# A change to a kernel

A Trainium2 kernel in raw Bass. Each change is traced through the code before it is run; then its result is given, and at the end why.

## The inputs

From the reference program:

~~~python
kernel_name = 'mk_xattn_ffn_d4_seqx_r8_213d5e'
~~~

The reference program's inputs, by name, type and shape:

~~~text
x: float32 [32, 64, 128]
ctx_1024: float32 [32, 64, 128]
mask_SxS2_ff0: float32 [64, 64]
L0_xattn_Lx: float32 [16, 128, 64]
L0_xattn_Ly: float32 [16, 128, 64]
L0_xattn_Lo: float32 [1, 16, 1, 64]
L0_xattn_Tx: float32 [16, 128, 64]
L0_xattn_Ty: float32 [16, 128, 64]
L0_xattn_To0: float32 [1, 16, 1, 64]
L0_xattn_To1: float32 [1, 1, 128]
L0_ffn_Wqkv: float32 [6, 128, 3072]
L0_ffn_q_scale: float32 [6, 64]
L0_ffn_k_scale: float32 [6, 64]
L0_ffn_Wo: float32 [6, 1024, 128]
L0_ffn_ln_g: float32 [6, 128]
L0_ffn_ln_b: float32 [6, 128]
L0_ffn_W1: float32 [6, 128, 682]
L0_ffn_b1: float32 [6, 682]
L0_ffn_W2: float32 [6, 341, 128]
L0_ffn_b2: float32 [6, 128]
L1_xattn_w_q: float32 [128, 128]
L1_xattn_b_q: float32 [128]
L1_xattn_w_k: float32 [128, 128]
L1_xattn_b_k: float32 [128]
L1_xattn_w_v: float32 [128, 128]
L1_xattn_b_v: float32 [128]
L1_xattn_w_out: float32 [128, 128]
L1_xattn_b_out: float32 [128]
L1_ffn_weight: float8_e4m3fn [128, 128]
L1_ffn_weight_scale: float32 []
L1_ffn_bias: float32 [128]
L2_xattn_Wq: float32 [128, 128]
L2_xattn_Wk: float32 [128, 128]
L2_xattn_Wv: float32 [128, 128]
L2_xattn_Wo: float32 [128, 128]
L2_xattn_bo: float32 [128]
L2_ffn_Wfc_s: float32 [128, 512]
L2_ffn_bfc_s: float32 [512]
L2_ffn_Wproj_s: float32 [512, 128]
L2_ffn_bproj_s: float32 [128]
L2_ffn_Wr: float32 [128, 8]
L2_ffn_Wfc: float32 [8, 128, 512]
L2_ffn_bfc: float32 [8, 512]
L2_ffn_Wproj: float32 [8, 512, 128]
L2_ffn_bproj: float32 [8, 128]
L3_xattn_Wq: float32 [128, 128]
L3_xattn_bq: float32 [128]
L3_xattn_Wk: float32 [128, 128]
L3_xattn_bk: float32 [128]
L3_xattn_Wv: float32 [128, 128]
L3_xattn_bv: float32 [128]
L3_xattn_Wo: float32 [128, 128]
L3_xattn_bo: float32 [128]
L3_ffn_Wp: float32 [128, 128]
L3_ffn_sim_matrix: float32 [8, 128]
L3_ffn_temperature: float32 []
L3_ffn_W1: float32 [8, 128, 512]
L3_ffn_b1: float32 [8, 512]
L3_ffn_W2: float32 [8, 512, 128]
L3_ffn_b2: float32 [8, 128]
~~~

## The kernel

This version passes the check below. Parts that the changes do not touch are left out, as marked.

~~~python
from contextlib import ExitStack
import numpy as np
import concourse.bass as bass
from concourse import mybir
F32 = mybir.dt.float32
BF16 = mybir.dt.bfloat16
I32 = mybir.dt.int32
ALU = mybir.AluOpType
ACT = mybir.ActivationFunctionType
AX = mybir.AxisListType
P = 128
SEQ = 64
TILES = 16
HEADS, HD = 16, 64
PAIRS = HEADS // 2
DEPTH = 6
# ... lines 17 to 23 left out
def build(nc, a, out):
    ctx = ExitStack()
    with ctx:
# ... lines 27 to 32 left out
        def sem(name, first=0):
# ... lines 34 to 46 left out
        k.stats = sb("stats", [P, 2, 6])
        k.mv = sb("mv", [P, 2, 2])
        k.rstd = sb("rstd", [P, 2, 1])
        k.normed = sb("normed", [P, 2, P])
# ... lines 51 to 54 left out
        k.logit = sb("logit", [P, 2, HEADS, SEQ])
        k.prob = sb("prob", [P, 2, HEADS, SEQ])
        k.probT = sb("probT", [P, PAIRS, P])
        k.oT = sb("oT", [P, PAIRS, P])
        k.top = sb("top", [P, 2, HEADS])
        k.den = sb("den", [P, 2, HEADS])
        k.rden = sb("rden", [P, 2, HEADS])
        k.w0 = pb("w0", [P, 1024])
        k.w1 = pb("w1", [P, 1024])
        k.w2 = pb("w2", [P, 1024])
        k.pt = pb("pt", [P, 512])
        k.py = pb("py", [P, 512])
# ... lines 67 to 102 left out
        k.s_cols = sb("s_cols", [P, 3, 3])
# ... lines 104 to 107 left out
        k.s_rows = sb("s_rows", [P, P])
        k.s_oT = sb("s_oT", [P, P])
# ... lines 110 to 168 left out
        k.s_psum = sem("s_psum", PHANTOM)
        k.masked = sem("masked", PHANTOM)
        k.top_ready = sem("top_ready", PHANTOM)
        k.shifted = sem("shifted", PHANTOM)
# ... lines 173 to 176 left out
        k.pT_psum = sem("pT_psum", PHANTOM)
        k.pT_ready = sem("pT_ready", PHANTOM)
        k.o_psum = sem("o_psum", PHANTOM)
        k.oT_ready = sem("oT_ready", PHANTOM)
        k.y_psum = sem("y_psum", PHANTOM)
        k.updated = sem("updated", PHANTOM)
        k.ctx_loaded = [sem("ctx_even"), sem("ctx_odd")]
        k.norm = Names()
        k.norm.stat = sem("norm_stat", PHANTOM)
        k.norm.mv = sem("norm_mv", PHANTOM)
        k.norm.eps = sem("norm_eps", PHANTOM)
        k.norm.rstd = sem("norm_rstd", PHANTOM)
        k.norm.normed = sem("norm_normed", PHANTOM)
# ... lines 190 to 239 left out
        k.d.s_psum = sem("small_s_psum", PHANTOM)
        k.d.top = sem("small_top", PHANTOM)
        k.d.shifted = sem("small_shifted", PHANTOM)
        k.d.exp = sem("small_exp", PHANTOM)
        k.d.den = sem("small_den", PHANTOM)
        k.d.rden = sem("small_rden", PHANTOM)
        k.d.pT_psum = sem("small_pT_psum", PHANTOM)
        k.d.pT_ready = sem("small_pT_ready", PHANTOM)
        k.d.o_psum = sem("small_o_psum", PHANTOM)
        k.d.rows = sem("small_rows", PHANTOM)
        k.d.o_turned = sem("small_o_turned", PHANTOM)
        k.d.oT_ready = sem("small_oT_ready", PHANTOM)
        k.d.y_psum = sem("small_y_psum", PHANTOM)
        k.d.updated = sem("small_updated", PHANTOM)
# ... lines 254 to 267 left out
        for n in (2, 3):
# ... lines 269 to 272 left out
            e.logits = sem(f"experts{n}_logits")
            e.below = sem(f"experts{n}_below")
            e.exp = sem(f"experts{n}_exp")
# ... lines 276 to 303 left out
        def _(sp):
            sync_program(nc, sp, k, a, out)
        @block.tensor
        def _(pe):
            tensor_program(nc, pe, k)
        @block.scalar
        def _(act):
            scalar_program(nc, act, k)
        @block.vector
        def _(dve):
            vector_program(nc, dve, k)
        @block.gpsimd
        def _(pool):
# ... lines 317 to 319 left out
def steps(eng, first, step):
    with eng.Fori(1, TILES - 2, 2) as t:
        step(first + t, 1, t)
        step(first + t + 1, 0, t + 1)
    step(first + (TILES - 1), 1, TILES - 1)
def tile(ap, t):
    return ap[:, t, :] if isinstance(t, int) else ap[:, bass.ds(t, 1), :].rearrange("p a n -> p (a n)")
def cross0_tensor(pe, k, first):
    def front(T, s):
        pe.wait_ge(k.norm.normed, T + 1)
        pe.wait_ge(k.xT_ready, T)
        pe.transpose(k.pt[:, 0:P], k.normed[:, s, :], k.ident[:, :]).then_inc(k.xT_psum, 1)
        pe.wait_ge(k.xT_ready, T + 1)
        pe.wait_ge(k.oT_ready, T - 1)
        for h in range(PAIRS):
            mm = pe.matmul(k.w0[:, h * P:(h + 1) * P], k.a_ly[:, h * P:(h + 1) * P], k.xT[:, s, :],
                           start=True, stop=True)
        mm.then_inc(k.q_psum, 1)
        pe.wait_ge(k.ctx_loaded[s], 8 * (T - s - first) + 16)
        pe.wait_ge(k.masked, T)
        for h in range(PAIRS):
            mm = pe.matmul(k.w1[:, h * P:(h + 1) * P], k.a_lx[:, h * P:(h + 1) * P], k.ctxT[:, s, :],
                           start=True, stop=True)
        mm.then_inc(k.k_psum, 1)
        pe.wait_ge(k.pT_ready, T - 1)
        for b in range(2):
            for p in range(2):
                mm = pe.matmul(k.w2[64 * p:64 * p + 64, 512 * b:512 * b + 512],
                               k.ctxT[:, s, 64 * b:64 * b + 64], k.a_tx[:, p, :], start=True, stop=True)
        mm.then_inc(k.v_psum, 1)
    def step(T, s, t):
        front(T, s)
        attend_tail_tensor(pe, k, T - 1, 1 - s, k.a_ty, k.a_to1, k.qT_ready)
        wait_apart(pe, k, k.qT_ready, T + 1)
        pe.wait_ge(k.kT_ready, T + 1)
        scores_tensor(pe, k, s)
# ... lines 356 to 361 left out
def wait_apart(eng, k, s, value):
    if not isinstance(value, int):
        eng.to_reg(value)
    eng.wait_ge(k.consts, 5)
    eng.wait_ge(s, value)
# ... lines 367 to 370 left out
def scores_tensor(pe, k, s):
# ... lines 372 to 378 left out
    mm.then_inc(k.s_psum, 1)
def attend_tail_tensor(pe, k, T, s, w_out, b_out, w0_free, ahead=1):
    pe.wait_ge(k.prob_ready, T + 1)
    pe.wait_ge(k.v_ready, T + 1 + ahead)
    for h in range(PAIRS):
        mm = pe.transpose(k.w2[:, h * P:(h + 1) * P], k.prob[:, s, 2 * h:2 * h + 2, :].rearrange("p a m -> p (a m)"), k.ident[:, :])
    mm.then_inc(k.pT_psum, 1)
    wait_apart(pe, k, k.pT_ready, T + 1)
    pe.wait_ge(w0_free, T + 1 + ahead)
# ... lines 388 to 394 left out
    mm.then_inc(k.o_psum, 1)
    pe.wait_ge(k.oT_ready, T + 1)
    pe.wait_ge(k.updated, T)
# ... lines 398 to 402 left out
    mm.then_inc(k.y_psum, 1)
def cross0_scalar(act, k, first):
    def front(T, s):
        act.wait_ge(k.xT_psum, T + 1)
        act.copy(k.xT[:, s, :], k.pt[:, 0:P]).then_inc(k.xT_ready, 1)
    def fill(T, s):
        act.wait_ge(k.k_psum, T + 1)
        act.copy(k.kT[:, s, :, :], k.w1[:, :]).then_inc(k.kT_ready, 1)
        act.wait_ge(k.v_psum, T + 1)
        act.copy(k.v2[:, s, :, :], k.w2[:, :]).then_inc(k.v_ready, 1)
    def step(T, s, t):
        front(T, s)
        exp_scalar(act, k, T - 1, 1 - s, 0.125)
        fill(T, s)
        probT_scalar(act, k, T - 1)
# ... lines 418 to 422 left out
def exp_scalar(act, k, T, s, scale):
    act.wait_ge(k.shifted, T + 1)
    act.activation(k.prob[:, s, :, :], k.logit[:, s, :, :], ACT.Exp, scale=scale).then_inc(k.exp_ready, 1)
def probT_scalar(act, k, T):
    act.wait_ge(k.pT_psum, T + 1)
    act.wait_ge(k.o_psum, T)
    act.copy(k.probT[:, :, :], k.w2[:, :]).then_inc(k.pT_ready, 1)
def softmax_shift_vector(dve, k, T, s, mask):
    dve.wait_ge(k.s_psum, T + 1)
    flat = k.logit[:, s, :, :]
    dve.tensor_tensor(flat.rearrange("p (h a) m -> p a h m", a=2),
                      k.w1[:, :].rearrange("p (a h m) -> p a h m", a=2, m=SEQ),
                      mask[:, None, None, :].broadcast_to([P, 2, PAIRS, SEQ]), ALU.add).then_inc(k.masked, 1)
    dve.wait_ge(k.masked, T + 1)
    dve.tensor_reduce(k.top[:, s, :], flat, AX.X, ALU.max).then_inc(k.top_ready, 1)
    dve.wait_ge(k.top_ready, T + 1)
    dve.tensor_tensor(flat, flat, k.top[:, s, :, None].broadcast_to([P, HEADS, SEQ]),
                      ALU.subtract).then_inc(k.shifted, 1)
def softmax_sum_vector(dve, k, T, s):
    dve.wait_ge(k.exp_ready, T + 1)
    dve.tensor_reduce(k.den[:, s, :], k.prob[:, s, :, :], AX.X,
                      ALU.add).then_inc(k.den_ready, 1)
    dve.wait_ge(k.den_ready, T + 1)
    dve.reciprocal(k.rden[:, s, :], k.den[:, s, :]).then_inc(k.rden_ready, 1)
def softmax_scale_gpsimd(pool, k, T, s):
    pool.wait_ge(k.rden_ready, T + 1)
    flat = k.prob[:, s, :, :]
    pool.tensor_tensor(flat, flat, k.rden[:, s, :, None].broadcast_to([P, HEADS, SEQ]),
                       ALU.mult).then_inc(k.prob_ready, 1)
def stats_vector(dve, k, n, T, s, rows):
    dve.bn_stats(k.stats[:, s, :], rows).then_inc(n.stat, 1)
    wait_apart(dve, k, n.stat, T + 1)
    dve.bn_aggr(k.mv[:, s, :], k.stats[:, s, :]).then_inc(n.mv, 1)
def normalise_vector(dve, k, n, T, s, rows, to):
    dve.wait_ge(n.rstd, T + 1)
    return dve.tensor_scalar(to, rows, k.mv[:, s, 0:1], k.rstd[:, s, :], ALU.subtract, ALU.mult)
def rstd_gpsimd(pool, k, n, T, s):
    pool.wait_ge(n.mv, T + 1)
    pool.tensor_tensor(k.rstd[:, s, :], k.mv[:, s, 1:2], k.eps[:, 0:1], ALU.add).then_inc(n.eps, 1)
    pool.wait_ge(n.eps, T + 1)
    pool.tensor_tensor(k.rstd[:, s, :], k.rstd[:, s, :], k.power[:, 0:1], ALU.pow).then_inc(n.rstd, 1)
def cross0_vector(dve, k, first):
    def norm(T, s, t):
        rows = tile(k.x, t)
        stats_vector(dve, k, k.norm, T, s, rows)
        dve.wait_ge(k.xT_psum, T - 1)
        normalise_vector(dve, k, k.norm, T, s, rows, k.normed[:, s, :]).then_inc(k.norm.normed, 1)
    def q_bias(T, s):
        dve.wait_ge(k.q_psum, T + 1)
        dve.tensor_tensor(k.qT[:, s, :, :], k.w0[:, :].rearrange("p (h n) -> p h n", n=P),
                          k.a_lo[:, :, None].broadcast_to([P, PAIRS, P]), ALU.add).then_inc(k.qT_ready, 1)
    def tail(T, t):
        dve.wait_ge(k.o_psum, T + 1)
        dve.wait_ge(k.y_psum, T)
        dve.tensor_tensor(k.oT[:, :, :], k.w0[:, :].rearrange("p (h n) -> p h n", n=P),
                          k.a_to0[:, :, None].broadcast_to([P, PAIRS, P]), ALU.add).then_inc(k.oT_ready, 1)
        dve.wait_ge(k.y_psum, T + 1)
        dve.tensor_tensor(tile(k.x, t), tile(k.x, t), k.py[:, 0:P], ALU.add).then_inc(k.updated, 1)
    def step(T, s, t):
        norm(T, s, t)
        softmax_shift_vector(dve, k, T - 1, 1 - s, k.a_mask)
        q_bias(T, s)
        softmax_sum_vector(dve, k, T - 1, 1 - s)
        tail(T - 1, t - 1)
# ... lines 487 to 489 left out
    last = first + TILES - 1
# ... lines 491 to 493 left out
def cross0_gpsimd(pool, k, first):
    def step(T, s, t):
        rstd_gpsimd(pool, k, k.norm, T, s)
        softmax_scale_gpsimd(pool, k, T - 1, 1 - s)
# ... lines 498 to 500 left out
def fresh_vector(dve, k, n):
# ... lines 502 to 508 left out
    for t in range(TILES):
        last = dve.tensor_scalar(k.y[:, t, :], k.x[:, t, :], k.mv4[:, t, 0:1], k.rstd4[:, t:t + 1],
                                 ALU.subtract, ALU.mult)
    last.then_inc(k.all_normed, 1)
def fresh_gpsimd(pool, k, n):
    pool.wait_ge(k.all_mv, n)
    pool.tensor_tensor(k.rstd4[:, :], k.mv4[:, :, 1], k.eps[:, 0:1].broadcast_to([P, TILES]),
                       ALU.add).then_inc(k.all_eps, 1)
# ... lines 517 to 520 left out
def local_steps(eng, first, step):
    def single(i):
        step(first + i, i % 2, i, [0 <= i + n < TILES for n in (2, 1, 0, -1, -2, -3)])
# ... lines 524 to 531 left out
def local_tensor(pe, k, first):
    def step(T, s, t, has):
        _, after, this, before, before2, before3 = has
# ... lines 535 to 544 left out
        if before:
            if before3:
                wait_apart(pe, k, k.oT_ready, T - 2)
# ... lines 548 to 557 left out
        if this:
            if before2:
                pe.wait_ge(k.shifted, T - 1)
# ... lines 561 to 566 left out
        if before3:
            pe.wait_ge(k.oT_ready, T - 2)
            pe.wait_ge(k.updated, T - 3)
# ... lines 570 to 580 left out
        if before2:
# ... lines 582 to 587 left out
            mm.then_inc(k.pT_psum, 1)
        if before:
            if this:
                pe.wait_ge(k.k_turned, T + 1)
            else:
                pe.wait_ge(k.shifted, T - 1)
# ... lines 594 to 598 left out
        if before2:
            wait_apart(pe, k, k.pT_ready, T - 1)
# ... lines 601 to 608 left out
            mm.then_inc(k.o_psum, 1)
        if before3:
            rows(range(PAIRS // 2, PAIRS)).then_inc(k.y_psum, 1)
        if before:
# ... lines 613 to 627 left out
            mm.then_inc(k.s_psum, 1)
    def rows(pairs):
        for h in pairs:
            mm = pe.matmul(k.py[:, 0:P], k.oT[:, h, :], k.b_wo[:, h, :], start=(h == 0), stop=(h == PAIRS - 1))
        return mm
# ... lines 633 to 640 left out
def local_scalar(act, k, first, qfirst):
    def copy_y(T, s, t):
        act.copy(k.ytile[:, s, :], tile(k.y, t)).then_inc(k.y_copied, 1)
    def shift(T, s):
        act.wait_ge(k.xT_psum, T + 1)
        act.copy(k.sT[0:64, s, :], k.pt[0:64, 0:P])
        act.copy(k.sT[64:P, s, :].rearrange("p (b n) -> p b n", b=2)[:, :, 1:SEQ],
                 k.pt[64:P, 0:P].rearrange("p (b n) -> p b n", b=2)[:, :, 0:SEQ - 1]).then_inc(k.half_shifted, 1)
    def step(T, s, t, has):
        after2, after, this, before, before2, _ = has
        if before2:
            for half, (shifted, ready) in enumerate(((k.low_shifted, k.low_exp), (k.shifted, k.exp_ready))):
                heads = slice(8 * half, 8 * half + 8)
                act.wait_ge(shifted, T - 1)
                act.activation(k.prob[:, s, heads, :], k.logit[:, s, heads, :], ACT.Exp, scale=8.0).then_inc(ready, 1)
        if this:
            act.wait_ge(k.q_psum, T + 1)
            act.wait_ge(k.q_norm2, T)
            act.activation(k.sq[:, 0, :, :], k.w0[:, :], ACT.Square).then_inc(k.q_squared, 1)
        if this:
            act.wait_ge(k.k_psum, T + 1)
            act.wait_ge(k.k_norm2, T)
            act.activation(k.sq[:, 1, :, :], k.w1[:, :], ACT.Square).then_inc(k.k_squared, 1)
        if before:
            act.wait_ge(k.v_psum, T)
            act.copy(k.v2[:, 1 - s, :, :], k.w2[:, :]).then_inc(k.v_ready, 1)
        if before:
            act.wait_ge(k.qT_psum, T)
            act.copy(k.qT[:, 1 - s, :, :], k.w0[:, :]).then_inc(k.qT_ready, 1)
        if before2:
            act.wait_ge(k.pT_psum, T - 1)
            act.copy(k.probT[:, :, :], k.w2[:, :]).then_inc(k.pT_ready, 1)
        if before:
            act.wait_ge(k.kT_psum, T)
            act.copy(k.kT[:, 1 - s, :, :], k.w1[:, :]).then_inc(k.kT_ready, 1)
        if after:
            shift(T + 1, 1 - s)
        if after2:
            copy_y(T + 2, s, t + 2)
        if before2:
            act.wait_ge(k.o_psum, T - 1)
            act.wait_ge(k.y_psum, T - 2)
            act.copy(k.oT[:, :, :], k.w2[:, :]).then_inc(k.oT_ready, 1)
# ... lines 684 to 690 left out
def local_vector(dve, k, first):
    def rotate(T, s, i, w, turned, squared, transposed, added):
# ... lines 693 to 699 left out
        for to, of in ((slice(0, half), slice(half, HD)), (slice(half, HD), slice(0, half))):
            last = dve.tensor_tensor(k.turned[:, i, :, to], heads[:, :, of],
                                     k.rot[:, 2 * i + 1, None, to].broadcast_to([P, HEADS, half]), ALU.mult)
        last.then_inc(turned, 1)
    def reciprocal_norms(T, s):
# ... lines 705 to 711 left out
        dve.tensor_scalar(r.bitcast(I32), m.bitcast(I32), -0.5, float(0x5f3759df), ALU.mult,
                          ALU.add).then_inc(k.newton_step, 1)
        for n in range(3):
            dve.wait_ge(k.newton_step, T * NEWTON + (2 + 3 * n))
            dve.tensor_tensor(u, r, r, ALU.mult).then_inc(k.newton_step, 1)
            dve.wait_ge(k.newton_step, T * NEWTON + (3 + 3 * n))
            dve.scalar_tensor_tensor(out=u, in0=u, scalar=-0.5, in1=m, op0=ALU.mult,
                                     op1=ALU.mult).then_inc(k.newton_step, 1)
            dve.wait_ge(k.newton_step, T * NEWTON + (4 + 3 * n))
            dve.scalar_tensor_tensor(out=r, in0=u, scalar=1.5, in1=r, op0=ALU.add,
                                     op1=ALU.mult).then_inc(k.newton_step, 1)
    def step(T, s, t, has):
        _, _, this, _, before2, before3 = has
        if before2:
            scores = k.w1[:, :].rearrange("p (a h m) -> p h a m", a=2, m=SEQ)
            by_pair = (lambda ap: ap.rearrange("p (h a) m -> p h a m", a=2) if len(ap.shape) == 3
                       else ap.rearrange("p (h a) -> p h a", a=2))
            dve.wait_ge(k.s_psum, T - 1)
            dve.tensor_reduce(by_pair(k.top[:, s, :]), scores, AX.X, ALU.max).then_inc(k.top_ready, 1)
            dve.wait_ge(k.top_ready, T - 1)
            for half, shifted in enumerate((k.low_shifted, k.shifted)):
                heads, pairs = slice(8 * half, 8 * half + 8), slice(4 * half, 4 * half + 4)
                dve.tensor_tensor(by_pair(k.logit[:, s, heads, :]), scores[:, pairs, :, :],
                                  by_pair(k.top[:, s, heads])[:, :, :, None].broadcast_to([P, PAIRS // 2, 2, SEQ]),
                                  ALU.subtract).then_inc(shifted, 1)
            for half, ready in enumerate((k.low_exp, k.exp_ready)):
                heads = slice(8 * half, 8 * half + 8)
                dve.wait_ge(ready, T - 1)
                last = dve.tensor_reduce(k.den[:, s, heads], k.prob[:, s, heads, :], AX.X, ALU.add)
            last.then_inc(k.den_ready, 1)
            dve.wait_ge(k.den_ready, T - 1)
            dve.reciprocal(k.rden[:, s, :], k.den[:, s, :]).then_inc(k.rden_ready, 1)
        if this:
            rotate(T, s, 0, k.w0, k.q_turned, k.q_squared, k.qT_psum, k.q_added)
            rotate(T, s, 1, k.w1, k.k_turned, k.k_squared, k.kT_psum, k.k_added)
            for i, norm2 in enumerate((k.q_norm2, k.k_norm2)):
                dve.tensor_reduce(k.norm2[:, i, :], k.sq[:, i, :, :], AX.X, ALU.add).then_inc(norm2, 1)
            reciprocal_norms(T, s)
        if before3:
            dve.wait_ge(k.y_psum, T - 2)
            dve.tensor_tensor(tile(k.y, t - 3), tile(k.y, t - 3), k.py[:, 0:P], ALU.add).then_inc(k.updated, 1)
    dve.wait_ge(k.b_loaded, B_LOADS * (first - PHANTOM))
    dve.tensor_tensor(k.rot[:, :, :].rearrange("p a d -> p (a d)"), k.rope[:, :], k.b_scales[:, :],
                      ALU.mult).then_inc(k.rot_ready, 1)
    dve.wait_ge(k.rot_ready, (first - PHANTOM) // TILES)
    local_steps(dve, first, step)
def local_gpsimd(pool, k, first):
    def norm(T, s, i, added, final):
        pool.wait_ge(added, T + 1)
        pool.tensor_tensor(k.straights[s][:, i, :, :], k.straights[s][:, i, :, :],
                           k.rnorms[:, s, i, :, None].broadcast_to([P, HEADS, HD]), ALU.mult).then_inc(final, 1)
    def add(T, s, i, turned, added):
        pool.wait_ge(turned, T + 1)
        pool.tensor_tensor(k.straights[s][:, i, :, :], k.straights[s][:, i, :, :], k.turned[:, i, :, :],
                           ALU.add).then_inc(added, 1)
    def step(T, s, t, has):
        _, _, this, before, before2, _ = has
        if before:
            pool.wait_ge(k.newton_step, T * NEWTON)
            norm(T - 1, 1 - s, 0, k.q_added, k.q_final)
            norm(T - 1, 1 - s, 1, k.k_added, k.k_final)
        if before2:
            softmax_scale_gpsimd(pool, k, T - 2, s)
        if this:
            add(T, s, 0, k.q_turned, k.q_added)
            add(T, s, 1, k.k_turned, k.k_added)
    local_steps(pool, first, step)
QUADS = TILES // 4
def gated_tensor(pe, k, first, qfirst):
    def front(Q, q, s):
        pe.wait_ge(k.xnT_ready, Q)
        pe.matmul(k.pt[:, 0:256].rearrange("p (j d) -> p j d", j=4), k.shift[:, :], k.y[:, 4 * q:4 * q + 4, 64:P],
                  start=True, stop=True).then_inc(k.sh_psum, 1)
        pe.wait_ge(k.quad_normed, Q + 1)
        pe.wait_ge(k.xs_high, Q + 1)
        for j in range(4):
            mm = pe.transpose(k.pt[:, j * P:(j + 1) * P], k.xs[:, s, j, :], k.ident[:, :])
        mm.then_inc(k.quad_turned, 1)
    def hidden(Q, s):
        pe.wait_ge(k.xnT_ready, Q + 1)
        for c, (at, n) in enumerate(CHUNKS):
            w = (k.w0, k.w1, k.w2)[c]
# ... lines 794 to 797 left out
    def output(Q):
        pe.wait_ge(k.y_done, Q)
        pe.wait_ge(k.hid_ready, 3 * Q + 3)
        for j in range(4):
            for c, (at, n) in enumerate(CHUNKS):
                pe.matmul(k.py[:, j * P:(j + 1) * P], k.hid[0:n, c, j * P:(j + 1) * P], k.c_w2[0:n, c, :],
                          start=(c == 0), stop=False)
            mm = pe.matmul(k.py[:, j * P:(j + 1) * P], k.ones[0:1, :], k.c_b2[0:1, :], start=False, stop=True)
        mm.then_inc(k.out_psum, 1)
    pe.wait_ge(k.c_loaded, C_LOADS * (first - PHANTOM))
    pe.wait_ge(k.updated, first + TILES)
    front(qfirst, 0, 0)
    for q in range(QUADS):
        if q + 1 < QUADS:
            front(qfirst + (q + 1), q + 1, (q + 1) % 2)
        hidden(qfirst + q, q % 2)
        output(qfirst + q)
def gated_scalar(act, k, first, qfirst):
    def front(Q, q, s):
        act.wait_ge(k.quad_turned, Q - 1)
        act.copy(k.xs[:, s, :, 0:64], k.y[:, 4 * q:4 * q + 4, 0:64]).then_inc(k.xs_low, 1)
        act.wait_ge(k.sh_psum, Q + 1)
        act.copy(k.xs[:, s, :, 64:P], k.pt[:, 0:256].rearrange("p (j d) -> p j d", j=4)).then_inc(k.xs_high, 1)
    def gelu(Q):
        for c, (at, n) in enumerate(CHUNKS):
            act.wait_ge(k.hid_psum, 3 * Q + (c + 1))
            act.wait_ge(k.hid_ready, 3 * Q + (c - 2))
            act.activation(k.gate[0:n, c, :], (k.w0, k.w1, k.w2)[c][0:n, 0:512], ACT.Gelu,
                           bias=k.c_cols[0:n, 5 + c:6 + c]).then_inc(k.gated, 1)
    act.wait_ge(k.updated, first + TILES)
    act.wait_ge(k.c_loaded, C_LOADS * (first - PHANTOM))
    front(qfirst, 0, 0)
    for q in range(QUADS):
        if q + 1 < QUADS:
            front(qfirst + (q + 1), q + 1, (q + 1) % 2)
        gelu(qfirst + q)
def gated_vector(dve, k, first, qfirst):
    def front(Q, q, s):
        dve.wait_ge(k.xs_low, Q + 1)
        dve.wait_ge(k.xs_high, Q + 1)
        for j in range(4):
            last = dve.bn_stats(k.stats4[:, 4 * s + j, :], k.xs[:, s, j, :])
        last.then_inc(k.quad_stat, 1)
        wait_apart(dve, k, k.quad_stat, Q + 1)
        for j in range(4):
            last = dve.bn_aggr(k.mv4[:, 4 * s + j, :], k.stats4[:, 4 * s + j, :])
        last.then_inc(k.quad_mv, 1)
        dve.wait_ge(k.quad_rstd, Q + 1)
        for j in range(4):
            last = dve.tensor_scalar(k.xs[:, s, j, :], k.xs[:, s, j, :], k.mv4[:, 4 * s + j, 0:1],
                                     k.rstd4[:, 4 * s + j:4 * s + j + 1], ALU.subtract, ALU.mult)
        last.then_inc(k.quad_normed, 1)
        dve.wait_ge(k.quad_turned, Q + 1)
        dve.tensor_scalar(k.xnT[:, s, :], k.pt[:, :], k.c_cols[:, 0:1], k.c_cols[:, 1:2],
                          ALU.mult, ALU.add).then_inc(k.xnT_ready, 1)
    def hidden(Q):
        for c, (at, n) in enumerate(CHUNKS):
            dve.wait_ge(k.gated, 3 * Q + (c + 1))
            dve.wait_ge(k.out_psum, Q)
            dve.scalar_tensor_tensor(out=k.hid[0:n, c, :], in0=(k.w0, k.w1, k.w2)[c][0:n, 512:1024],
                                     scalar=k.c_cols[0:n, 2 + c:3 + c], in1=k.gate[0:n, c, :],
                                     op0=ALU.add, op1=ALU.mult).then_inc(k.hid_ready, 1)
    def output(Q, q):
        dve.wait_ge(k.out_psum, Q + 1)
        rows = k.y[:, 4 * q:4 * q + 4, :].rearrange("p j n -> p (j n)")
        dve.tensor_tensor(rows, rows, k.py[:, :], ALU.add).then_inc(k.y_done, 1)
    dve.wait_ge(k.c_loaded, C_LOADS * (first - PHANTOM))
    front(qfirst, 0, 0)
    for q in range(QUADS):
        if q + 1 < QUADS:
            front(qfirst + (q + 1), q + 1, (q + 1) % 2)
        hidden(qfirst + q)
        output(qfirst + q, q)
def gated_gpsimd(pool, k, first, qfirst):
    for q in range(QUADS):
        Q, s = qfirst + q, q % 2
        r = k.rstd4[:, 4 * s:4 * s + 4]
        pool.wait_ge(k.quad_mv, Q + 1)
# ... lines 876 to 899 stand in the diff
        for b in range(2):
            for g in range(2):
                r = slice(64 * g, 64 * g + 64)
# ... lines 903 to 922 stand in the diff
        pe.wait_ge(d.oT_ready, T + 1)
# ... lines 924 to 937 stand in the diff
        act.wait_ge(d.xT_psum, T + 1)
# ... lines 939 to 1015 stand in the diff
        rstd_gpsimd(pool, k, k.norm, T + TILES, s)
    step(first, 0, 0)
    steps(pool, first, step)
def quantise_vector(dve, k):
    q = k.quant
    w = k.s_w[:, 2, :, :]
    dve.tensor_reduce(k.wmax[:, :], w, AX.X, ALU.max, apply_absolute_value=True).then_inc(q.wmax, 1)
    dve.wait_ge(q.turned, 1)
    link(dve, k, dve.tensor_reduce(k.wmaxT[:, :], k.pt[0:4, 0:P], AX.X, ALU.max))
    dve.tensor_scalar(k.wdiag[:, :], k.ident[0:4, 0:4], k.wmaxT[:, 0:1], None, ALU.mult).then_inc(q.diag, 1)
    dve.wait_ge(q.spread, 1)
    link(dve, k, dve.tensor_scalar(k.wstep[:, :], k.pt[:, P:P + 4], 1.0 / 127.0, None, ALU.mult))
    link(dve, k, dve.reciprocal(k.wrstep[:, :], k.wstep[:, :]))
    wide = (lambda c: c[:, :, None].broadcast_to([P, 4, P]))
    link(dve, k, dve.tensor_tensor(w, w, wide(k.wrstep), ALU.mult))
    link(dve, k, dve.tensor_scalar(w, w, 12582912.0, 12582912.0, ALU.add, ALU.subtract))
    link(dve, k, dve.tensor_scalar(w, w, -128.0, 127.0, ALU.max, ALU.min))
    dve.tensor_tensor(w, w, wide(k.wstep), ALU.mult).then_inc(q.done, 1)
def quantise_tensor(pe, k):
    pe.wait_ge(k.quant.wmax, 1)
    pe.transpose(k.pt[0:4, 0:P], k.wmax[:, :], k.ident[:, :]).then_inc(k.quant.turned, 1)
    pe.wait_ge(k.quant.diag, 1)
    pe.matmul(k.pt[:, P:P + 4], k.ones4[:, :], k.wdiag[:, :], start=True, stop=True).then_inc(k.quant.spread, 1)
    pe.wait_ge(k.quant.done, 1)
def fp8_weight_vector(dve, k):
    integer = mybir.dt.int32
    link(dve, k, dve.tensor_copy(k.f_int[:, :], k.f_bytes[:, :]))
    link(dve, k, dve.tensor_scalar(k.f_mag[:, :], k.f_int[:, :], 127, None, ALU.bitwise_and))
    link(dve, k, dve.tensor_scalar(k.f_low[:, :], k.f_mag[:, :], 2.0 ** -9, 2.0 ** -6, ALU.mult, ALU.min))
    link(dve, k, dve.tensor_scalar(k.f_val[:, :].bitcast(integer), k.f_mag[:, :], 20, None, ALU.logical_shift_left))
    link(dve, k, dve.scalar_tensor_tensor(out=k.f_val[:, :], in0=k.f_val[:, :], scalar=2.0 ** 120,
                                          in1=k.f_low[:, :], op0=ALU.mult, op1=ALU.max))
    link(dve, k, dve.tensor_scalar(k.f_low[:, :], k.f_int[:, :], 128.0, -2.0, ALU.is_ge, ALU.mult))
    dve.scalar_tensor_tensor(out=k.f_w[:, :], in0=k.f_low[:, :], scalar=1.0, in1=k.f_val[:, :],
                             op0=ALU.add, op1=ALU.mult).then_inc(k.f.weight, 1)
def fp8_vector(dve, k):
    f = k.f
    y, words = k.y[:, :, :], k.logit[:, :, :, :].rearrange("p a h n -> p (a h n)").rearrange("p (t n) -> p t n", n=P)
    wide = (lambda c: c[:, :, None].broadcast_to([P, TILES, P]))
    dve.wait_ge(k.all_normed, 2)
    link(dve, k, dve.tensor_reduce(k.f_scale[:, :], y, AX.X, ALU.max, apply_absolute_value=True))
    link(dve, k, dve.tensor_scalar(k.f_scale[:, :], k.f_scale[:, :], 1e-12, 1.0 / 448.0, ALU.max, ALU.mult))
    link(dve, k, dve.reciprocal(k.f_rscale[:, :], k.f_scale[:, :]))
    link(dve, k, dve.tensor_tensor(y, y, wide(k.f_rscale), ALU.mult))
    link(dve, k, dve.tensor_scalar(words.bitcast(mybir.dt.int32), y.bitcast(mybir.dt.int32), 0x7F800000, None,
                                   ALU.bitwise_and))
    link(dve, k, dve.tensor_scalar(words, words, 2.0 ** -6, 1.5 * 2.0 ** 20, ALU.max, ALU.mult))
    link(dve, k, dve.tensor_tensor(y, y, words, ALU.add))
    dve.tensor_tensor(k.f_q[:, :, :], y, words, ALU.subtract).then_inc(f.quantised, 1)
    link(dve, k, dve.tensor_tensor(k.x[:, :, :], k.x[:, :, :], k.f_bias[:, None, :].broadcast_to([P, TILES, P]),
                                   ALU.add))
    link(dve, k, dve.tensor_scalar(k.f_scale[:, :], k.f_scale[:, :], k.f_ws[:, 0:1], None, ALU.mult))
    for t in range(TILES):
        w = k.w1 if t < 8 else k.w2
        if t % 8 == 0:
            dve.wait_ge(f.product, t // 8 + 1)
        last = dve.scalar_tensor_tensor(out=k.x[:, t, :], in0=w[:, (t % 8) * P:(t % 8 + 1) * P],
                                        scalar=k.f_scale[:, t:t + 1], in1=k.x[:, t, :], op0=ALU.mult, op1=ALU.add)
    last.then_inc(f.done, 1)
    dve.wait_ge(f.done, 1)
def fp8_tensor(pe, k):
    f, turned = k.f, k.w0[:, :].bitcast(BF16)
    pe.wait_ge(f.quantised, 1)
    pe.wait_ge(f.weight, 1)
    for t in range(TILES):
        mm = pe.transpose(turned[:, t * P:(t + 1) * P], k.f_q[:, t, :], k.ident16[:, :])
        if t % 8 == 7:
            mm.then_inc(f.turned, 1)
    for t in range(TILES):
        if t % 8 == 0:
            pe.wait_ge(f.qT, t // 8 + 1)
        w = k.w1 if t < 8 else k.w2
        mm = pe.matmul(w[:, (t % 8) * P:(t % 8 + 1) * P], k.f_qT[:, t, :], k.f_w[:, :], start=True, stop=True)
        if t % 8 == 7:
            mm.then_inc(f.product, 1)
def fp8_scalar(act, k):
    f, turned = k.f, k.w0[:, :].bitcast(BF16)
    for c in range(2):
        act.wait_ge(f.turned, c + 1)
        act.copy(k.f_qT[:, 8 * c:8 * c + 8, :], turned[:, 1024 * c:1024 * c + 1024]).then_inc(f.qT, 1)
def experts_prelude_tensor(pe, k, e, similar):
    for q in range(QUADS):
# ... lines 1098 to 1105 left out
        if similar:
            w = (k.w0, k.w1)[q // 2]
            pe.matmul(w[:, 512 * (q % 2):512 * (q % 2) + 512], k.m_wp[:, :], k.m_xT[:, q, :],
                      start=True, stop=True).then_inc(e.raw, 1)
        else:
            for j in range(4):
                t = 4 * q + j
                mm = pe.matmul(k.py[:, 8 * t:8 * t + 8], k.m_xT[:, q, j * P:(j + 1) * P], k.m_wr[:, :],
                               start=True, stop=True)
    if similar:
# ... lines 1116 to 1118 left out
        for t in range(TILES):
# ... lines 1120 to 1122 left out
            pe.matmul(k.py[:, 8 * t:8 * t + 8], k.m_projT[:, t * P:(t + 1) * P], k.m_wr[:, :], start=True, stop=True)
            mm = pe.matmul(k.py[:, P + t:P + t + 1], k.m_sq[:, t * P:(t + 1) * P], k.onescol[:, :],
                           start=True, stop=True)
    mm.then_inc(e.logits, 1)
def experts_tensor(pe, k, e, ne):
    bank = (lambda i: k.w2[:, 512 * (i % 2):512 * (i % 2) + 512])
    def quad(q):
        G = (lambda i: q * ne + (e.first + i))
        def hidden(i):
            for c in range(4):
                w = (k.w0, k.w1)[c // 2]
# ... lines 1134 to 1171 left out
def experts_scalar(act, k, e, ne, similar, gelu):
    for q in range(QUADS):
        act.wait_ge(e.turned, q + 1)
        act.copy(k.m_xT[:, q, :], k.pt[:, :]).then_inc(e.xnT, 1)
        if similar:
            w = (k.w0, k.w1)[q // 2][:, 512 * (q % 2):512 * (q % 2) + 512]
            act.wait_ge(e.raw, q + 1)
            act.copy(k.m_projT[:, 512 * q:512 * q + 512], w).then_inc(e.projT, 1)
            act.activation(k.m_sq[:, 512 * q:512 * q + 512], w, ACT.Square).then_inc(e.squares, 1)
    if similar:
        act.wait_ge(e.sim_turned, 1)
        act.copy(k.m_wr[:, :], k.pt[:, 0:8]).then_inc(e.sim_T, 1)
    act.wait_ge(e.below, 1)
    act.activation(k.m_exp[:, :, :], k.m_exp[:, :, :], ACT.Exp).then_inc(e.exp, 1)
    with act.Fori(0, QUADS) as q:
        for i in range(ne):
            G = q * ne + (e.first + i)
            for c in range(4):
# ... lines 1190 to 1193 left out
                act.activation(k.m_hid[i % 2][:, c, :], w[:, 512 * (c % 2):512 * (c % 2) + 512], gelu,
                               bias=k.m_bfc[:, i, c:c + 1]).then_inc(e.hid_ready, 1)
    for c in range(2):
        act.wait_ge(e.gate_turned, c + 1)
        act.copy(k.m_gateT[0:ne, 1024 * c:1024 * c + 1024], (k.w0, k.w1)[c][0:ne, :]).then_inc(e.gateT, 1)
def similar_vector(dve, k, e):
    dve.wait_ge(e.loaded, 16 * EXPERT3_LOADS)
    link(dve, k, dve.tensor_tensor(k.m_simsq[:, :], k.m_sim[:, :], k.m_sim[:, :], ALU.mult))
    dve.reciprocal(k.m_rtemp[:, :], k.m_temp[:, :]).then_inc(e.cooled, 1)
    dve.tensor_reduce(k.m_simn[:, :], k.m_simsq[:, :], AX.X, ALU.add).then_inc(e.sim_norm2, 1)
    dve.wait_ge(e.sim_rnorm, 1)
    dve.tensor_scalar(k.m_sim[:, :], k.m_sim[:, :], k.m_simn[:, 0:1], None, ALU.mult).then_inc(e.sim_scaled, 1)
def gates_vector(dve, k, e, similar):
    lg, wide = k.m_logit[:, :, :], [P, TILES, 8]
    dve.wait_ge(e.logits, 1)
    raw = k.py[:, 0:P].rearrange("p (t e) -> p t e", e=8)
    if similar:
        dve.tensor_copy(k.m_norm2[:, :], k.py[:, P:P + TILES]).then_inc(e.norm2, 1)
# ... lines 1212 to 1218 left out
    dve.tensor_tensor(k.m_exp[:, :, :], lg, k.m_top[:, :, None].broadcast_to(wide), ALU.subtract).then_inc(e.below, 1)
# ... lines 1220 to 1229 left out
    dve.wait_ge(e.exp, 1)
# ... lines 1231 to 1234 left out
    dve.tensor_tensor(k.m_gate[:, :, 0:8], k.m_exp[:, :, :], k.m_top[:, :, None].broadcast_to(wide),
                      ALU.mult).then_inc(e.gates, 1)
    dve.wait_ge(e.gates, 1)
def experts_vector(dve, k, e, ne, similar):
# ... lines 1239 to 1241 left out
    with dve.Fori(0, QUADS) as q:
        for i in range(ne):
# ... lines 1244 to 1247 left out
            dve.tensor_tensor(k.m_scaled[:, i % 2, :, :], bank,
                              k.m_gate[:, bass.ds(q * 4, 4), i:i + 1].broadcast_to([P, 4, P]),
                              ALU.mult).then_inc(e.scaled, 1)
    dve.wait_ge(e.added, e.first + ne * QUADS)
    for c in range(2):
        dve.wait_ge(e.bias_psum, c + 1)
        rows = k.x[:, 8 * c:8 * c + 8, :].rearrange("p t n -> p (t n)")
        dve.tensor_tensor(rows, rows, (k.w2, k.w0)[c][:, :], ALU.add).then_inc(e.done, 1)
    dve.wait_ge(e.done, 2)
def experts_gpsimd(pool, k, e, ne, similar):
# ... lines 1258 to 1266 left out
    with pool.Fori(0, QUADS) as q:
        for i in range(ne):
            G = q * ne + (e.first + i)
            rows = k.x[:, bass.ds(q * 4, 4), :]
            wait_apart(pool, k, e.scaled, G + 1)
            pool.wait_ge(e.added, G)
            pool.tensor_tensor(rows, rows, k.m_scaled[:, i % 2, :, :], ALU.add).then_inc(e.added, 1)
# ... lines 1274 to 1301 left out
def small_ctx(sp, k, a, n):
    first, ctx = PHANTOM + TILES * n, a["ctxT"]
    before = (k.v_psum, PHANTOM + TILES) if n == 0 else (k.d.v_psum, first)
    for s in range(2):
        sp.wait_ge(*before)
# ... lines 1307 to 1323 left out
def sync_program(nc, sp, k, a, out):
    first = PHANTOM
# ... lines 1326 to 1337 left out
    sp.wait_ge(k.updated, PHANTOM + TILES)
    load_experts(sp, k, a, 2, k.e[0], 9)
    with sp.Fori(1, DEPTH) as d:
        sp.wait_ge(k.updated, d * TILES + (PHANTOM + TILES))
# ... lines 1342 to 1352 left out
def tensor_program(nc, pe, k):
# ... lines 1354 to 1367 left out
    pe.wait_ge(k.d.updated, PHANTOM + 2 * TILES)
# ... lines 1369 to 1375 left out
    pe.wait_ge(k.d.updated, PHANTOM + 3 * TILES)
# ... lines 1377 to 1392 left out
def vector_program(nc, dve, k):
# ... lines 1394 to 1402 left out
    dve.wait_ge(k.updated, PHANTOM + TILES)
# ... lines 1404 to 1409 left out
    dve.tensor_tensor(k.x[:, :, :], k.x[:, :, :], k.y[:, :, :], ALU.add).then_inc(k.x_done, 1)
    dve.wait_ge(k.x_done, 1)
    small_vector(dve, k, 0)
    dve.wait_ge(k.d.updated, PHANTOM + TILES)
# ... lines 1414 to 1417 left out
    dve.wait_ge(k.d.updated, PHANTOM + 2 * TILES)
# ... lines 1419 to 1422 left out
    dve.wait_ge(k.d.updated, PHANTOM + 3 * TILES)
# ... lines 1424 to 1465 left out
def layout(i):
# ... lines 1467 to 1485 left out
    w2 = np.zeros((DEPTH, 3 * P, P), np.float32)
# ... lines 1487 to 1532 left out
~~~

## The check

Each version is built for the chip and then run in the instruction-level simulator with its race detector on. The run must end, and the outputs must be finite and agree with the reference within bounds. A version can fail by a data race, a semaphore race, a deadlock, NaN or inf, wrong values, a read of memory that it has not written, or a refusal by the build. The simulator fills memory that was never written with NaN and refuses most reads of bytes that still belong to an earlier tile.

## Change 1, to the kernel above

~~~diff
--- before.py
+++ after.py
@@ -876,24 +876,38 @@
         pool.tensor_tensor(r, k.mv4[:, 4 * s:4 * s + 4, 1], k.eps[:, 0:4], ALU.add).then_inc(k.quad_eps, 1)
         pool.wait_ge(k.quad_eps, Q + 1)
         pool.tensor_tensor(r, r, k.power[:, 0:4], ALU.pow).then_inc(k.quad_rstd, 1)
+def small_steps(eng, first, step):
+    def single(i):
+        step(first + i, i % 2, i, [0 <= i + n < TILES for n in (2, 1, 0, -1)])
+    single(0)
+    with eng.Fori(1, TILES - 4, 2) as t:
+        step(first + t, 1, t, [True] * 4)
+        step(first + t + 1, 0, t + 1, [True] * 4)
+    for i in range(TILES - 3, TILES + 1):
+        single(i)
 def small_tensor(pe, k, n):
     d, first = k.d, PHANTOM + TILES * n
-    def front(T, s):
+    def front(T, s, ahead=2):
         pe.wait_ge(k.norm.normed, T + (TILES + 1))
         pe.wait_ge(d.v_ready, T)
         pe.transpose(k.pt[:, 0:P], k.normed[:, s, :], k.ident[:, :]).then_inc(d.xT_psum, 1)
         pe.wait_ge(k.ctx_loaded[s], 8 * (T - s - first) + (16 + 128 * (n + 1)))
-        pe.wait_ge(d.oT_ready, T - 1)
+        if ahead:
+            pe.wait_ge(d.oT_ready, T - ahead)
         pe.matmul(k.w0[:, 512:512 + P], k.s_w[:, n, 1, :], k.ctxT[:, s, :], start=True, stop=True).then_inc(d.k_psum, 1)
         pe.wait_ge(d.xT_ready, T + 1)
-        pe.wait_ge(d.rows, T - 1)
+        if ahead:
+            pe.wait_ge(d.rows, T - ahead)
         pe.matmul(k.w0[:, 0:P], k.s_w[:, n, 0, :], k.xT[:, s, :], start=True, stop=True).then_inc(d.q_psum, 1)
+    def values(T, s):
         for p in range(2):
             for b in range(2):
                 mm = pe.matmul(k.pt[64 * p:64 * p + 64, 64 * b:64 * b + 64], k.ctxT[:, s, 64 * b:64 * b + 64],
                                k.s_w[:, n, 2, 64 * p:64 * p + 64], start=True, stop=True)
         mm.then_inc(d.v_psum, 1)
     def scores(T, s):
+        if not isinstance(T, int):
+            pe.to_reg(T)
         wait_apart(pe, k, d.q_ready, T + 1)
         pe.wait_ge(d.k8_ready, T + 1)
         pe.wait_ge(d.shifted, T)
@@ -903,20 +917,24 @@
                 mm = pe.matmul(k.w1[64 * b:64 * b + 64, 512 * g:512 * g + 512], k.s_qT[r, s, 64 * b:64 * b + 64],
                                k.s_k8[r, s, :, 64 * b:64 * b + 64], start=True, stop=True)
         mm.then_inc(d.s_psum, 1)
-    def tail(T, s, ahead=1):
+    def turn(T, s):
         pe.wait_ge(d.exp, T + 1)
         pe.wait_ge(d.pT_ready, T)
         for h in range(PAIRS):
             mm = pe.transpose(k.w2[:, h * P:(h + 1) * P],
                               k.prob[:, s, 2 * h:2 * h + 2, :].rearrange("p a m -> p (a m)"), k.ident[:, :])
         mm.then_inc(d.pT_psum, 1)
+    def attend(T, s, ahead):
+        if not isinstance(T, int):
+            pe.to_reg(T + 1 + ahead)
         wait_apart(pe, k, d.pT_ready, T + 1)
         pe.wait_ge(d.q_ready, T + 1 + ahead)
-        for b in range(2):
-            for h in range(PAIRS):
+        for h in range(PAIRS):
+            for b in range(2):
                 mm = pe.matmul(k.w0[64 * b:64 * b + 64, 16 * h:16 * h + 16], k.probT[:, h, 64 * b:64 * b + 64],
                                k.s_v[:, s, b, h, :, :].rearrange("p a d -> p (a d)"), start=True, stop=True)
         mm.then_inc(d.o_psum, 1)
+    def rows(T, ahead):
         pe.wait_ge(d.rows, T + 1)
         pe.wait_ge(d.k8_ready, T + 1 + ahead)
         pe.transpose(k.w0[:, 512:512 + P], k.s_rows[:, :], k.ident[:, :]).then_inc(d.o_turned, 1)
@@ -924,14 +942,23 @@
         pe.wait_ge(d.updated, T)
         pe.matmul(k.py[:, 0:P], k.s_oT[:, :], k.s_w[:, n, 3, :], start=True, stop=False)
         pe.matmul(k.py[:, 0:P], k.ones[0:1, :], k.s_bo[0:1, n, :], start=False, stop=True).then_inc(d.y_psum, 1)
-    def step(T, s, t):
-        front(T, s)
-        tail(T - 1, 1 - s)
-        scores(T, s)
-    front(first, 0)
-    scores(first, 0)
-    steps(pe, first, step)
-    tail(first + TILES - 1, 1, ahead=0)
+    def step(T, s, t, has):
+        _, after, this, before = has
+        if this:
+            scores(T, s)
+        if before:
+            turn(T - 1, 1 - s)
+        if after:
+            front(T + 1, 1 - s)
+        if before:
+            attend(T - 1, 1 - s, 2 if after else 1 if this else 0)
+        if after:
+            values(T + 1, 1 - s)
+        if before:
+            rows(T - 1, 2 if after else 1 if this else 0)
+    front(first, 0, ahead=0)
+    values(first, 0)
+    small_steps(pe, first, step)
 def small_scalar(act, k, n, scale):
     d, first = k.d, PHANTOM + TILES * n
     def front(T, s):
@@ -939,77 +966,79 @@
         act.copy(k.xT[:, s, :], k.pt[:, 0:P]).then_inc(d.xT_ready, 1)
         act.wait_ge(d.q_psum, T + 1)
         act.activation(k.s_qT[:, s, :], k.w0[:, 0:P], ACT.Identity, bias=k.s_cols[:, n, 0:1]).then_inc(d.q_ready, 1)
+    def values(T, s):
         act.wait_ge(d.v_psum, T + 1)
         for p in range(2):
             last = act.copy(k.s_v[64 * p:64 * p + 64, s, :, :, p, :],
                             k.pt[64 * p:64 * p + 64, 0:P].rearrange("p (b h d) -> p b h d", b=2, d=8))
         last.then_inc(d.v_ready, 1)
-    def exp(T, s):
-        act.wait_ge(d.shifted, T + 1)
-        act.activation(k.prob[:, s, :, :], k.logit[:, s, :, :], ACT.Exp, scale=scale).then_inc(d.exp, 1)
-    def tail(T):
-        act.wait_ge(d.pT_psum, T + 1)
-        act.wait_ge(d.o_psum, T)
-        act.copy(k.probT[:, :, :], k.w2[:, :]).then_inc(d.pT_ready, 1)
-        act.wait_ge(d.o_turned, T + 1)
-        act.wait_ge(d.y_psum, T)
-        act.activation(k.s_oT[:, :], k.w0[:, 512:512 + P], ACT.Identity,
-                       bias=k.s_cols[:, n, 2:3]).then_inc(d.oT_ready, 1)
-    def step(T, s, t):
-        exp(T - 1, 1 - s)
-        front(T, s)
-        tail(T - 1)
+    def step(T, s, t, has):
+        _, after, this, before = has
+        if before:
+            act.wait_ge(d.pT_psum, T)
+            act.wait_ge(d.o_psum, T - 1)
+            act.copy(k.probT[:, :, :], k.w2[:, :]).then_inc(d.pT_ready, 1)
+        if after:
+            front(T + 1, 1 - s)
+        if this:
+            act.wait_ge(d.shifted, T + 1)
+            act.activation(k.prob[:, s, :, :], k.logit[:, s, :, :], ACT.Exp, scale=scale).then_inc(d.exp, 1)
+        if after:
+            values(T + 1, 1 - s)
+        if before:
+            act.wait_ge(d.o_turned, T)
+            act.wait_ge(d.y_psum, T - 1)
+            act.activation(k.s_oT[:, :], k.w0[:, 512:512 + P], ACT.Identity,
+                           bias=k.s_cols[:, n, 2:3]).then_inc(d.oT_ready, 1)
     front(first, 0)
-    steps(act, first, step)
-    last = first + TILES - 1
-    exp(last, 1)
-    tail(last)
+    values(first, 0)
+    small_steps(act, first, step)
 def small_vector(dve, k, n):
     d, first = k.d, PHANTOM + TILES * n
-    def norm(T, s, t):
-        rows = tile(k.x, t)
-        stats_vector(dve, k, k.norm, T + TILES, s, rows)
+    def stats(T, s, t):
+        stats_vector(dve, k, k.norm, T + TILES, s, tile(k.x, t))
+    def normalise(T, s, t):
         dve.wait_ge(d.xT_psum, T - 1)
-        normalise_vector(dve, k, k.norm, T + TILES, s, rows, k.normed[:, s, :]).then_inc(k.norm.normed, 1)
+        normalise_vector(dve, k, k.norm, T + TILES, s, tile(k.x, t), k.normed[:, s, :]).then_inc(k.norm.normed, 1)
     def keys(T, s):
         dve.wait_ge(d.k_psum, T + 1)
         dve.scalar_tensor_tensor(out=k.s_k8[:, s, :, :], in0=k.w0[:, None, 512:512 + P].broadcast_to([P, 8, P]),
                                  scalar=k.s_cols[:, n, 1:2], in1=k.member[:, :, None].broadcast_to([P, 8, P]),
                                  op0=ALU.add, op1=ALU.mult).then_inc(d.k8_ready, 1)
-    def softmax(T, s):
-        logits = k.w1[:, :].rearrange("p (h m) -> p h m", m=SEQ)
-        dve.wait_ge(d.s_psum, T + 1)
-        dve.tensor_reduce(k.top[:, s, :], logits, AX.X, ALU.max).then_inc(d.top, 1)
-        dve.wait_ge(d.top, T + 1)
-        dve.tensor_tensor(k.logit[:, s, :, :], logits, k.top[:, s, :, None].broadcast_to([P, HEADS, SEQ]),
-                          ALU.subtract).then_inc(d.shifted, 1)
-    def total(T, s):
-        dve.wait_ge(d.exp, T + 1)
-        dve.tensor_reduce(k.den[:, s, :], k.prob[:, s, :, :], AX.X, ALU.add).then_inc(d.den, 1)
-        dve.wait_ge(d.den, T + 1)
-        dve.reciprocal(k.rden[:, s, :], k.den[:, s, :]).then_inc(d.rden, 1)
-    def tail(T, s, t):
-        dve.wait_ge(d.o_psum, T + 1)
-        dve.wait_ge(d.rden, T + 1)
-        dve.wait_ge(d.o_turned, T)
-        dve.tensor_tensor(k.s_rows[:, :].rearrange("p (h d) -> p h d", d=8),
-                          k.w0[:, 0:P].rearrange("p (h d) -> p h d", d=8),
-                          k.rden[:, s, :, None].broadcast_to([P, HEADS, 8]), ALU.mult).then_inc(d.rows, 1)
-        dve.wait_ge(d.y_psum, T + 1)
-        dve.tensor_tensor(tile(k.x, t), tile(k.x, t), k.py[:, 0:P], ALU.add).then_inc(d.updated, 1)
-    def step(T, s, t):
-        softmax(T - 1, 1 - s)
-        norm(T, s, t)
-        keys(T, s)
-        total(T - 1, 1 - s)
-        tail(T - 1, 1 - s, t - 1)
-    norm(first, 0, 0)
+    def step(T, s, t, has):
+        after2, after, this, before = has
+        if this:
+            logits = k.w1[:, :].rearrange("p (h m) -> p h m", m=SEQ)
+            dve.wait_ge(d.s_psum, T + 1)
+            dve.tensor_reduce(k.top[:, s, :], logits, AX.X, ALU.max).then_inc(d.top, 1)
+            dve.wait_ge(d.top, T + 1)
+            dve.tensor_tensor(k.logit[:, s, :, :], logits, k.top[:, s, :, None].broadcast_to([P, HEADS, SEQ]),
+                              ALU.subtract).then_inc(d.shifted, 1)
+        if after2:
+            stats(T + 2, s, t + 2)
+        if after:
+            keys(T + 1, 1 - s)
+        if before:
+            dve.wait_ge(d.exp, T)
+            dve.tensor_reduce(k.den[:, 1 - s, :], k.prob[:, 1 - s, :, :], AX.X, ALU.add).then_inc(d.den, 1)
+            dve.wait_ge(d.den, T)
+            dve.reciprocal(k.rden[:, 1 - s, :], k.den[:, 1 - s, :]).then_inc(d.rden, 1)
+            dve.wait_ge(d.o_psum, T)
+            dve.wait_ge(d.rden, T)
+            dve.wait_ge(d.o_turned, T - 1)
+            dve.tensor_tensor(k.s_rows[:, :].rearrange("p (h d) -> p h d", d=8),
+                              k.w0[:, 0:P].rearrange("p (h d) -> p h d", d=8),
+                              k.rden[:, 1 - s, :, None].broadcast_to([P, HEADS, 8]), ALU.mult).then_inc(d.rows, 1)
+        if after2:
+            normalise(T + 2, s, t + 2)
+        if before:
+            dve.wait_ge(d.y_psum, T)
+            dve.tensor_tensor(tile(k.x, t - 1), tile(k.x, t - 1), k.py[:, 0:P], ALU.add).then_inc(d.updated, 1)
+    for i in range(2):
+        stats(first + i, i, i)
+        normalise(first + i, i, i)
     keys(first, 0)
-    steps(dve, first, step)
-    last = first + TILES - 1
-    softmax(last, 1)
-    total(last, 1)
-    tail(last, 1, TILES - 1)
+    small_steps(dve, first, step)
 def small_gpsimd(pool, k, n):
     first = PHANTOM + TILES * n
     def step(T, s, t):
~~~

### Trace

1. Hunks in order.
 - `small_steps` is new: single 0, `Fori(1, 12, 2)` giving iterations 1..12, then singles 13..16, with flags for +2, +1, 0, -1.
 - `small_tensor.front` gains `ahead` and loses the value matmuls to `values`. It touches `pt`, `w0[0:128]` (w0 first bank) and `w0[512:640]` (w0 second bank), and waits on `oT_ready` and `rows`.
 - `scores` gains `to_reg`. `tail` becomes `turn` (w2), `attend` (w0 first bank, loops over b and h swapped) and `rows` (w0 second bank, py).
 - The PE order for T is scores(T), turn(T-1), front(T+1), attend(T-1), values(T+1), rows(T-1).
 - `small_scalar` order: probT(T-1), front(T+1), exp(T), values(T+1), oT(T-1).
 - `small_vector` order: shift(T), stats(T+2), keys(T+1), sums and rows(T-1), normalise(T+2), update(T-1), with two norms in the prologue.

2. Trip counts and flags. Loop t = 1,3,...,11 gives 1..12, and odd t has s=1. Single 13 has all flags (15 < 16), 14 lacks after2, 15 lacks after, and 16 has only before. Front runs for 0 (prologue) and 1..15, since i=14 has after. Norm runs for 0,1 and 2..15 (i=0..13). Each semaphore gets exactly 16 increments per layer. The largest loop index is t+1+2 = 14, in bounds.

3. w0 second bank, shared by keys and turned rows. Is it free for k(T+1)?
 - The last turned rows before it are those of T-2, and `d.oT_ready, T - ahead` becomes (T+1)-2 = T-1, which is the count after tile T-2.
 - The DVE read of k(T) is covered by scores(T), which waited `k8_ready, T+1`.
 - rows(T-1) then waits `k8_ready, T+1+ahead` = T-1+1+2 = T+2, so keys(T+1) have been read. ACT and DVE therefore never read this bank beside a PE write.

4. w0 first bank, shared by q and o. q(T+1) waits `rows` ≥ T-1 (tile T-2 scaled out), and q(T) was read because scores waited `q_ready` T+1. attend(T-1) waits `q_ready` ≥ T+2, so ACT has read q(T+1). At i=15 ahead=1 gives T+1; at i=16 ahead=0 gives T, and both counts exist. The DVE rows read follows `o_psum` T, after that ACT read. No overlap remains.

5. First front has ahead=0, so both waits vanish. For n≥1 does the previous layer's last tile cover it? `rows` on PE waits `d.rows, T + 1`, then `d.oT_ready, T + 1`, before its y matmul, so both reads are finished. For n=0, the gated `output` waits `hid_ready, 3 * Q + 3`, which follows the gelu and gating reads of w0. front(first+1) asks for first-1, trivially true, and needs no more.

6. pt. The transpose of T+1 waits `d.v_ready` ≥ T+1 (values of T copied). values(T+1) follows the q matmul, which waited `xT_ready` T+2, so the transpose has been copied. ACT reads stay inside these bounds.

7. s_v now has its slot refilled early: ACT values(T+1) writes slot 1-s, which attend(T-1) reads. On PE, attend(T-1) precedes values(T+1), and ACT waits `v_psum` T+2. The Trainium skill's tensor engine page states that matmuls start and complete in program order, so that count implies attend(T-1) has finished. The same argument covers s_qT and xT (`q_psum`, `xT_psum` after scores(T-1) and q(T-1)) and s_k8 (`k_psum` T+2 after scores(T-1)).

8. prob[s], written by exp(T), last held T-2. Its PE reader turn(T-2) ended before ACT's iteration T-1 passed `pT_psum` T-1. Its DVE reader is the den reduction of T-2 in DVE iteration T-1. DVE then waited `d.den` before later work, and ACT waits `shifted` T+1. logit[s] written by shift(T) was read by exp(T-2), and DVE iteration T-1 waited `exp` T-1. Both buffers are ordered by waits.

9. w1, w2, probT, s_rows, s_oT.
 - scores(T) waits `shifted` T.
 - turn(T-1) waits `pT_ready` T-1.
 - probT(T-1) waits `o_psum` T-1.
 - s_rows waits `o_turned` T-1.
 - s_oT waits `y_psum` T-1, and py waits `updated` T-1.
 Each is the count of tile T-2 (T-1 in the case of scores), as required.

10. Norm two tiles ahead. stats(T+2) overwrites mv[s] after normalise(T) two iterations earlier. Pool rewrites rstd[s] only after `n.mv` for T+2, whose `bn_aggr` stands behind a fresh `n.stat` wait and behind many waited DVE results. normalise(T+2) waits `xT_psum` T+1, so tile T has been transposed out of normed[s]. In the prologue, normalise(first+1) waits `xT_psum` first, already the starting or previous layer's count. x[t+2] is not written before its own update, so the statistics read the right residual.

11. Deadlock, middle trip T=first+5.
 - PE scores needs q_ready from ACT iteration T-1 and k8 from DVE iteration T-1.
 - turn needs exp(T-1) from ACT iteration T-1.
 - front(T+1) needs normalise(T+1), the end of DVE iteration T-1. It also needs values(T) and oT(T-2) of ACT iteration T-1, fed by PE iteration T-1.
 - ACT copies probT after turn, then xT. q needs `rows` of T-2, from the previous DVE iteration.
 - DVE shift(T) needs only scores(T), and keys(T+1) needs k of front.
 - attend needs pT and q_ready, and values needs only earlier work. DVE rows needs attend, PE rows needs DVE rows, oT follows, and the update follows y.
 No back edge appears. In the prologue, PE front(first) needs only normalise(first) from DVE, and normalise(first+1) needs no new PE work.

12. ctx. front(T+1,1-s) waits 8*((T+1)-(1-s)-first)+base, the same per-tile formula with s of that tile. For tile 5, slot 1, it is 32+base, the third load. Reloads are gated by v_psum in the printed start; the loop part is left out. v_psum of T-1 comes in PE iteration T-2, before load T+1 is needed, so per-tile v_psum gating cannot cycle.

13. The swapped b/h loops. Every matmul has start=True and stop=True, so no open sum can be disturbed, and each element is written once. b gives output partitions 0 or 64, legal starts. Two start=True writes only clear bits, not data. The added `to_reg` calls name values without touching memory. Register supply is not visible in the print, though `local_steps` bodies already use at least as many offsets.

14. Weighing. No wait is short and no cycle was found. The riskiest new access is the early reuse of `s_v[1-s]` by ACT while attend(T-1) reads it, closed by `act.wait_ge(d.v_psum, T + 1)` called with T+1, since values are issued behind attend on PE. Next is the k write to `w0[:, 512:640]`, closed by `pe.wait_ge(d.oT_ready, T - ahead)`. The forecast is that the version passes.

Verdict before the run: it passes the check (chance of passing: 85 in 100).

### Result

The version passed the check.

## Why change 1 passed

A near version deadlocked:

~~~text
DeadlockException: Deadlock detected!
simulate(): machine quiescent with 15 timeline(s) still parked — deadlock:
  Core 0: PE waits for ACT, ACT waits for PE.
  The program has branches, so an instruction said to be still to come may never run.
  Core 0: PE is stuck at I-2117 (Matmult, kernel.py:896): small_oT_ready (Sem193) is 2 and must be >= 3. ACT I-4549 (Activation, kernel.py:989) would add 1, but comes 6 instructions after I-4539, where ACT is stuck; 17 more instructions would add to it.
  Core 0: ACT is stuck at I-4539 (Activation, kernel.py:966): small_q_psum (Sem176) is 4 and must be >= 5. PE I-2122 (Matmult, kernel.py:899) would a
~~~

From that version to this one:

~~~diff
--- before.py
+++ after.py
@@ -888,13 +888,15 @@
 def small_tensor(pe, k, n):
     d, first = k.d, PHANTOM + TILES * n
-    def front(T, s):
+    def front(T, s, ahead=2):
         pe.wait_ge(k.norm.normed, T + (TILES + 1))
         pe.wait_ge(d.v_ready, T)
         pe.transpose(k.pt[:, 0:P], k.normed[:, s, :], k.ident[:, :]).then_inc(d.xT_psum, 1)
         pe.wait_ge(k.ctx_loaded[s], 8 * (T - s - first) + (16 + 128 * (n + 1)))
-        pe.wait_ge(d.oT_ready, T - 1)
+        if ahead:
+            pe.wait_ge(d.oT_ready, T - ahead)
         pe.matmul(k.w0[:, 512:512 + P], k.s_w[:, n, 1, :], k.ctxT[:, s, :], start=True, stop=True).then_inc(d.k_psum, 1)
         pe.wait_ge(d.xT_ready, T + 1)
-        pe.wait_ge(d.rows, T - 1)
+        if ahead:
+            pe.wait_ge(d.rows, T - ahead)
         pe.matmul(k.w0[:, 0:P], k.s_w[:, n, 0, :], k.xT[:, s, :], start=True, stop=True).then_inc(d.q_psum, 1)
     def values(T, s):
@@ -955,5 +957,5 @@
         if before:
             rows(T - 1, 2 if after else 1 if this else 0)
-    front(first, 0)
+    front(first, 0, ahead=0)
     values(first, 0)
     small_steps(pe, first, step)
~~~

The riskiest place is `front(T + 1, 1 - s)`, which PE now issues before `attend(T - 1, ...)` and `rows(T - 1, ...)`. The second bank of `w0` must be free for the new key product, yet the wait may ask only for work already issued. `pe.wait_ge(d.oT_ready, T - ahead)` with `ahead=2` meets both: for tile T+1 it asks for T-1, the count after tile T-2, whose turned rows were the last ones there.

The near version had `pe.wait_ge(d.oT_ready, T - 1)`. For tile T+1 that asks for T, the count after tile T-1. That increment needs `d.o_turned` from `rows(T - 1, ...)`, later on the same PE queue.

The message shows this: PE stands at the matmul behind `small_oT_ready`, 2 where 3 is needed. ACT would add it, but waits in its own `front` for `small_q_psum`, 4 where 5 is needed, from a PE matmul after the stuck one. These counts fit the front of the layer's third tile, with starting counts of 2 (inferred).

`pe.wait_ge(d.rows, T - 1)` would block likewise, since those rows need the later `attend` (not run alone). The deciding rule comes from the code and the message: an in-order queue cannot wait for what its own later instruction enables.

On a chip. No chip run of this version is shown, and a pass in the simulator leaves that open.

The trace in hindsight. The forecast was right. Step 11 decided it: it ran the cross-engine order for a middle trip and found that, of the older tiles' tails, `front` needs only oT(T-2) and the rows of T-2. Step 3 recounted the wait as (T+1)-2 = T-1 and closed the bank reuse; step 4 did the same for the first bank. Step 5 took the call order before `small_tensor` from left-out lines, step 12 rested on left-out reload lines, and step 13 guessed at register supply. The pass settles these three doubts for the build and simulator only.

To carry over. When a software pipeline moves a tile's front ahead of an older tile's tail on one queue, recount each wait in the front. The count must cover the last user of the buffer, and it must not depend on work issued later on that queue.
